# Seeding of the two score PSUM buffers with the softmax shift: which engine seeds which buffer, and what each seed waits for

A Trainium2 kernel in raw Bass, reviewed for correctness before it was run.

## The reference

~~~python
import numpy as np
import jax
import jax.numpy as jnp
def _softmax(x, axis=-1):
    return jax.nn.softmax(x, axis=axis)
def _gelu(x):
    return jax.nn.gelu(x, approximate=True)
def _silu(x):
    return jax.nn.silu(x)
def _sigmoid(x):
    return jax.nn.sigmoid(x)
def _layernorm(x, axis=-1, eps=1e-05):
    m = jnp.mean(x, axis=axis, keepdims=True)
    v = jnp.var(x, axis=axis, keepdims=True)
    return (x - m) / jnp.sqrt(v + eps)
def _scatter_add(tgt, idx, src, axis=0):
    return tgt.at[idx].add(src)
def _segment_sum(src, seg, n):
    return jax.ops.segment_sum(src, seg, n)
kernel_name = 'mk_xattn_ffn_d1_seqx_r4_ae9dfa'
def setup_inputs(seed: int=0):
    np.random.seed(seed)
    _w = jnp.asarray
    def _rec_inputs():
        import jax
        import jax.numpy as jnp
        _rk = jax.random.key(seed)
        x = -0.0002928 + 1 * jax.random.normal(jax.random.fold_in(_rk, 1), (1, 2048, 256), jnp.float32)
        _lenS = 2048 - jax.random.randint(jax.random.fold_in(_rk, 7), (1,), 0, max(1, 2048 // 4) + 1, jnp.int32)
        _lenS2 = 1601 - jax.random.randint(jax.random.fold_in(_rk, 8), (1,), 0, max(1, 1601 // 4) + 1, jnp.int32)
        _ctx_768P = jax.random.normal(jax.random.fold_in(_rk, 11), (1, 16, 192), jnp.float32)
        _ctx_768c = jax.random.dirichlet(jax.random.fold_in(_rk, 511), 0.3 * jnp.ones((16,), jnp.float32), (1, 1601))
        _ctx_768t = jnp.einsum('bsk,bkd->bsd', _ctx_768c, _ctx_768P)
        _ctx_768t = _ctx_768t * jax.lax.rsqrt(jnp.mean(jnp.square(_ctx_768t)) + 1e-12) * 0.953939
        ctx_768 = 2.09791e-05 + 1.00001 * (_ctx_768t + 0.3 * jax.random.normal(jax.random.fold_in(_rk, 611), (1, 1601, 192), jnp.float32))
        _validS = jnp.arange(2048)[None, :] < _lenS[:, None]
        _validS2 = jnp.arange(1601)[None, :] < _lenS2[:, None]
        _causal = jnp.tril(jnp.ones((2048, 2048), dtype=bool))
        mask_BxS2_bf1 = jnp.ones((1, 1601), dtype=bool)
        return (x, ctx_768, mask_BxS2_bf1)
    x, ctx_768, mask_BxS2_bf1 = _rec_inputs()
    def _L0_xattn_setup():
        import jax, jax.numpy as jnp
        import numpy as np
        import math
        B, N, M = (4, 256, 256)
        DIM, CTX_DIM = (256, 192)
        HEADS, DIM_HEAD = (16, 64)
        INNER = HEADS * DIM_HEAD
        def layer_norm(t, g, eps=1e-05):
            mean = jnp.mean(t, axis=-1, keepdims=True)
            var = jnp.mean((t - mean) ** 2, axis=-1, keepdims=True)
            return (t - mean) * jax.lax.rsqrt(var + eps) * g
        key = jax.random.key(seed)
        ks = jax.random.split(key, 8)
        return {'x': jax.random.normal(ks[0], (B, N, DIM), jnp.float32), 'context': jax.random.normal(ks[1], (B, M, CTX_DIM), jnp.float32), 'mask': jnp.ones((B, M), dtype=bool), 'g_norm': jnp.ones((DIM,), jnp.float32), 'null_kv': jax.random.normal(ks[2], (2, DIM_HEAD), jnp.float32), 'Wq': jax.random.normal(ks[3], (DIM, INNER), jnp.float32) * DIM ** (-0.5), 'Wkv': jax.random.normal(ks[4], (CTX_DIM, 2 * INNER), jnp.float32) * CTX_DIM ** (-0.5), 'Wout': jax.random.normal(ks[5], (INNER, DIM), jnp.float32) * INNER ** (-0.5), 'g_out': jnp.ones((DIM,), jnp.float32)}
    _L0_xattn_all = _L0_xattn_setup()
    _L0_xattn_in = {k: v for k, v in _L0_xattn_all.items() if k in ('g_norm', 'null_kv', 'Wq', 'Wkv', 'Wout', 'g_out')}
    del _L0_xattn_all
    def _L0_ffn_setup():
        import jax, jax.numpy as jnp
        import numpy as np
        import math
        D_IN = 256
        FEATURES = (1024, 1024, 256)
        BATCH, SEQ = (8, 512)
        def _conn_dense(kernel_bool, x):
            w = jnp.where(kernel_bool, jnp.float32(1.0), jnp.float32(-1.0))
            return x @ w
        key = jax.random.key(seed)
        kx, kk0, kk1, kk2 = jax.random.split(key, 4)
        x = jax.random.normal(kx, (BATCH, SEQ, D_IN), dtype=jnp.float32)
        k0 = jax.random.randint(kk0, (2 * D_IN, FEATURES[0]), 0, 2).astype(jnp.bool_)
        k1 = jax.random.randint(kk1, (FEATURES[0], FEATURES[1]), 0, 2).astype(jnp.bool_)
        k2 = jax.random.randint(kk2, (FEATURES[1], FEATURES[2]), 0, 2).astype(jnp.bool_)
        s0 = jnp.asarray(1.0 / math.sqrt(2 * D_IN), dtype=jnp.float32)
        s1 = jnp.asarray(1.0 / math.sqrt(FEATURES[0]), dtype=jnp.float32)
        s2 = jnp.asarray(1.0 / math.sqrt(FEATURES[1]), dtype=jnp.float32)
        return {'x': x, 'k0': k0, 'k1': k1, 'k2': k2, 's0': s0, 's1': s1, 's2': s2}
    _L0_ffn_all = _L0_ffn_setup()
    _L0_ffn_in = {k: v for k, v in _L0_ffn_all.items() if k in ('k0', 'k1', 'k2', 's0', 's1', 's2')}
    del _L0_ffn_all
    return {'x': x, 'ctx_768': ctx_768, 'mask_BxS2_bf1': mask_BxS2_bf1, 'L0_xattn_g_norm': _L0_xattn_in['g_norm'], 'L0_xattn_null_kv': _L0_xattn_in['null_kv'], 'L0_xattn_Wq': _L0_xattn_in['Wq'], 'L0_xattn_Wkv': _L0_xattn_in['Wkv'], 'L0_xattn_Wout': _L0_xattn_in['Wout'], 'L0_xattn_g_out': _L0_xattn_in['g_out'], 'L0_ffn_k0': _L0_ffn_in['k0'], 'L0_ffn_k1': _L0_ffn_in['k1'], 'L0_ffn_k2': _L0_ffn_in['k2'], 'L0_ffn_s0': _L0_ffn_in['s0'], 'L0_ffn_s1': _L0_ffn_in['s1'], 'L0_ffn_s2': _L0_ffn_in['s2']}
def reference(x, ctx_768, mask_BxS2_bf1, L0_xattn_g_norm, L0_xattn_null_kv, L0_xattn_Wq, L0_xattn_Wkv, L0_xattn_Wout, L0_xattn_g_out, L0_ffn_k0, L0_ffn_k1, L0_ffn_k2, L0_ffn_s0, L0_ffn_s1, L0_ffn_s2):
    import jax
    import jax.numpy as jnp
    def _L0_xattn_ref(x, context, mask, g_norm, null_kv, Wq, Wkv, Wout, g_out):
        import jax, jax.numpy as jnp
        import numpy as np
        import math
        B, N, M = (4, 256, 256)
        DIM, CTX_DIM = (256, 192)
        HEADS, DIM_HEAD = (16, 64)
        INNER = HEADS * DIM_HEAD
        def layer_norm(t, g, eps=1e-05):
            mean = jnp.mean(t, axis=-1, keepdims=True)
            var = jnp.mean((t - mean) ** 2, axis=-1, keepdims=True)
            return (t - mean) * jax.lax.rsqrt(var + eps) * g
        b = x.shape[0]
        scale = DIM_HEAD ** (-0.5)
        sqrt_scale = math.sqrt(scale)
        x = layer_norm(x, g_norm)
        q = x @ Wq
        kv = context @ Wkv
        k, v = jnp.split(kv, 2, axis=-1)
        def to_heads(t):
            return t.reshape(b, t.shape[1], HEADS, DIM_HEAD).transpose(0, 2, 1, 3)
        q, k, v = (to_heads(q), to_heads(k), to_heads(v))
        nk = jnp.broadcast_to(null_kv[0], (b, HEADS, 1, DIM_HEAD))
        nv = jnp.broadcast_to(null_kv[1], (b, HEADS, 1, DIM_HEAD))
        k = jnp.concatenate([nk, k], axis=2)
        v = jnp.concatenate([nv, v], axis=2)
        q = q * sqrt_scale
        k = k * sqrt_scale
        sim = jnp.einsum('bhid,bhjd->bhij', q, k)
        max_neg = -jnp.finfo(sim.dtype).max
        full_mask = jnp.pad(mask, ((0, 0), (1, 0)), constant_values=True)
        sim = jnp.where(full_mask[:, None, None, :], sim, max_neg)
        attn = jax.nn.softmax(sim.astype(jnp.float32), axis=-1).astype(sim.dtype)
        out = jnp.einsum('bhij,bhjd->bhid', attn, v)
        out = out.transpose(0, 2, 1, 3).reshape(b, -1, INNER)
        out = out @ Wout
        return layer_norm(out, g_out)
    def _L0_ffn_ref(x, k0, k1, k2, s0, s1, s2):
        import jax, jax.numpy as jnp
        import numpy as np
        import math
        D_IN = 256
        FEATURES = (1024, 1024, 256)
        BATCH, SEQ = (8, 512)
        def _conn_dense(kernel_bool, x):
            w = jnp.where(kernel_bool, jnp.float32(1.0), jnp.float32(-1.0))
            return x @ w
        h = jnp.concatenate([x, -x], axis=-1)
        h = s0 * _conn_dense(k0, h)
        h = jax.nn.relu(h) * 2
        h = s1 * _conn_dense(k1, h)
        h = jax.nn.relu(h) * 2
        h = s2 * _conn_dense(k2, h)
        return h
    x = x + _L0_xattn_ref(_layernorm(x, axis=-1), ctx_768, mask_BxS2_bf1, L0_xattn_g_norm, L0_xattn_null_kv, L0_xattn_Wq, L0_xattn_Wkv, L0_xattn_Wout, L0_xattn_g_out)
    x = x + _L0_ffn_ref(_layernorm(x, axis=-1), L0_ffn_k0, L0_ffn_k1, L0_ffn_k2, L0_ffn_s0, L0_ffn_s1, L0_ffn_s2)
    return x
_drawn_inputs = setup_inputs
def setup_inputs(seed=0):
    import zlib
    import numpy as np
    out = dict(_drawn_inputs(seed))
    spreads = {'L0_xattn_g_norm': (1.0, 0.2), 'L0_xattn_g_out': (1.0, 0.2)}
    factors = {'L0_xattn_null_kv': 8.0}
    for name, (base, spread) in spreads.items():
        noise = np.random.default_rng([zlib.crc32(name.encode()), seed]).standard_normal(out[name].shape)
        drawn = base * np.exp(spread * noise) if base else spread * noise
        out[name] = jnp.asarray(drawn.astype(out[name].dtype))
    for name, factor in factors.items():
        out[name] = (out[name] * factor).astype(out[name].dtype)
    return out
~~~

## The kernel before

This version failed with a data race:

~~~text
RaceCondition: Single-core race (core 0)
WRITE(ps_s0) without proper synchronization with prior op READ(ps_s0) which is DVE instruction #100, but this WRITE is only synchronized with DVE instructions through #99.
Prior Instruction I-5319 : DVE TensorReduce wait:S[x_made]>=20 out=[dt.float32@mxh_60_set+8:[[32, 128], [16, 2]]] in=[dt.float32@ps_s0_set:[[1024, 128], [512, 2], [1, 512]]] op=AluOpType.max axis=AxisListType.X  update:S[x_free]++1
Current Instruction I-5324 : DVE TensorCopy wait:S[shift_set0]>=16 out=[dt.float32@ps_s0_set:[[1024, 128], [1, 1024]]] in=[dt.float32@shift0_64_set:[[1024, 128], [1, 1024]]]  update:S[seeded0]++1
~~~

Parts that the change does not touch are left out, as marked.

~~~python
from contextlib import ExitStack
import concourse.bass as bass
from concourse import mybir
F32 = mybir.dt.float32
F32R = mybir.dt.float32r
U8 = mybir.dt.uint8
ALU = mybir.AluOpType
ACT = mybir.ActivationFunctionType
AX = mybir.AxisListType
P = 128
SEQ, DIM = 2048, 256
CTX, CDIM = 1601, 192
HEADS, HD = 16, 64
INNER = HEADS * HD
PAIRS = HEADS // 2
QT = SEQ // P
QB, QW = 4, 512
DC = DIM // P
KEYS = CTX + 1
KT = (KEYS + P - 1) // P
KPAD = KT * P
NULL_TILE, NULL_ROW = CTX // P, CTX % P
CAUG = CDIM + 2
C1 = CAUG - P
KCH = KPAD // 4
MXW = 512
MXF = KEYS // MXW
MXR = KEYS - MXF * MXW
MXJ = 4 * MXF + 1
QH = QT // 2
SW = QW // 2
FF = 1024
FK = FF // P
EPS = 1e-5
SCALE = float(HD) ** -0.5
MASKED = -30000.0
STEPS = QB * KT
CYCLES = STEPS // 2
RING = 8
S_BUFS = 2
BY_VECTOR = {QB * PAIRS - 2: (2, 3, 4, 5), QB * PAIRS - 1: (5, 6, 7, 8)}
BY_TENSOR = {b: (12,) for b in range(QB * PAIRS - 1)} | {QB * PAIRS - 1: (11, 12)}
assert STEPS % 2 == 0 and (STEPS - RING // 2) % RING == 0
assert MXF == 3 and 0 < MXR and MXR % 2 == 0 and 4 * MXR <= 512 and KPAD % 4 == 0
CT_N = (KT + 1) // 2
XT_N = QT // 2
V_BESIDE_K = [0, 2, 2, 3]
K_AT, Q_AT, MX_AT, L_AT, C_AT = (4, 5, 6, 10), (11, 14, 18, 24), (22, 3, 9, 16), (9, 15, 22, 2), (17, 18)
RECIP_AT = (11, 17, 24, 4)
HEAD_SA = 8
# ... lines 51 to 80 left out
PLAN_FIRST, X_FIRST, Y_FIRST = plan_pair(True, False)
PLAN, X_PAIR, Y_PAIR = plan_pair(False, False)
PLAN_LAST, X_LAST, Y_LAST = plan_pair(False, True)
# ... lines 84 to 111 left out
HEAD, HEAD_X, HEAD_Y = plan_head()
# ... lines 113 to 138 left out
ROOT, ORDER = plan_chain()
CHAIN_N = len(ORDER)
# ... lines 141 to 144 left out
def xattn_ffn_kernel(nc, x, ctx_in, mask, g_norm, null_kv, wq, wkv, wout, g_out, k0, k1, k2, s0, s1, s2, out):
    v_dram = nc.dram_tensor("v_scratch", [PAIRS, P, KT, P], F32, kind="Internal").ap()
    o_dram = nc.dram_tensor("o_scratch", [PAIRS, P, SEQ], F32, kind="Internal").ap()
    s_dram = nc.dram_tensor("s_scratch", [PAIRS, QB, 2, QW], F32, kind="Internal").ap()
    m_dram = nc.dram_tensor("m_scratch", [PAIRS, QB, 2, QW], F32, kind="Internal").ap()
    r_dram = nc.dram_tensor("r_scratch", [PAIRS, QB, 2, QW], F32, kind="Internal").ap()
    with ExitStack() as es:
        def psum(name, shape):
            return es.enter_context(nc.psum_tensor(name, shape, F32))
        def sem(name):
            return es.enter_context(nc.semaphore(name))
# ... lines 156 to 178 left out
        rowbuf = [sb(f"rowbuf{r}", [8, P]) for r in range(2)]
        at["shift"] = at[""]
        shift = [sb(f"shift{r}", [P, 2, QW]) for r in range(2)]
        s8, r8 = sb("s8", [P, 8]), sb("r8", [P, 8])
        s_sb, rb = sb("s_sb", [P, SW]), sb("rb", [P, QW])
# ... lines 184 to 246 left out
        acc_d = sb("acc_d", [P, 2, QW], region="sum")
        fT = [sb(f"fT{m}", [P, QW], region="shift") for m in range(DC)]
        assert at["late"] <= nc.sbuf_usable_end, (at["late"], nc.sbuf_usable_end)
        yhi = sb("yhi", [P, DC, QW], F32R, region="tail1")
# ... lines 251 to 266 left out
        y0rs = [sb(f"y0rs{r}", [P, 4], region="vp0") for r in range(2)]
        ps_s = [psum(f"ps_s{r}", [P, 2, 512]) for r in range(S_BUFS)]
        ps_o = [psum(f"ps_o{r}", [P, 512]) for r in range(2)]
        ps_x = psum("ps_x", [P, 2, 512])
        ps_tr = ps_c = [ps_s[0][:, g, :] for g in range(2)]
        ps_v = [ps_s[1][:, g, :] for g in range(2)]
        ps_t = ps_o
        ps_f = [ps_x[:, 0, :], ps_x[:, 1, :], ps_s[1][:, 0, :]]
        ps_last = ps_s[1][:, 1, :]
        ld_ctx = [sem(f"ld_ctx{c}") for c in range(3)]
        ld_mask, ld_x, ld_g = sem("ld_mask"), [sem(f"ld_x{c}") for c in range(4)], sem("ld_g")
# ... lines 278 to 286 left out
        tr_made, tr_free = sem("tr_made"), sem("tr_free")
        vh_made, vh_free = sem("vh_made"), sem("vh_free")
        v_stored = [sem(f"v_stored{r}") for r in range(2)]
        ln_stats, ln_var, ln_sd, ln_rs, ln_out = sem("ln_stats"), sem("ln_var"), sem("ln_sd"), sem("ln_rs"), sem("ln_out")
        x_made, x_free = sem("x_made"), sem("x_free")
        y_job_made, y_job_free = sem("y_job_made"), sem("y_job_free")
        w_loaded = [sem(f"w_loaded{u}") for u in range(2)]
        v_loaded = [sem(f"v_loaded{u}") for u in range(2)]
        k_hi, k_lo, q_hi, q_lo = sem("k_hi"), sem("k_lo"), sem("q_hi"), sem("q_lo")
        shift_stored, shift_set = sem("shift_stored"), [sem(f"shift_set{qb}") for qb in range(QB)]
        seeded = [sem(f"seeded{r}") for r in range(S_BUFS)]
        mx_made, row_made = sem("mx_made"), sem("row_made")
        s_made = sem("s_made")
        p_made = sem("p_made")
        pv_done = sem("pv_done")
        sums_p, sums_d = sem("sums_p"), sem("sums_d")
# ... lines 303 to 326 left out
        def x_count(j, pair):
            if pair is None:
                return j
            return X_PAIR * pair[0] + HEAD_X + j
        def head_x(j):
            return ps_s[0] if j % 2 else ps_x
        def y_count(j, pair):
            if pair is None:
# ... lines 335 to 340 left out
        def slot(u, s):
            return (STEPS * u + s) % RING
        FIRST_PAIR, LAST_PAIR = (0, 0, 0), (PAIRS - 1, (PAIRS - 1) // 2, (PAIRS - 1) % 2)
        def after(pair):
# ... lines 345 to 363 left out
        def _(sp):
# ... lines 365 to 391 left out
            def store_v(kt):
                sp.wait_ge(vh_free, 2 * (kt + 1))
                sp.dma_start(v_dram[:, :, kt, :].rearrange("r p d -> p r d"),
                             vsb[kt % 2][:, :].rearrange("p (r d) -> p r d", d=P)).then_inc(v_stored[kt % 2], 16)
# ... lines 396 to 399 left out
            def spread_shift(n, qb):
                b = blocks(n, qb)
                sp.wait_ge(shift_stored, 16 * (b + 1))
                if b >= 2:
                    for r in range(S_BUFS):
                        sp.wait_ge(seeded[r], steps_of_bank(r, b - 1))
                sp.dma_start(shift[qb % 2][:, :, :], m_dram[n, qb].unsqueeze(0).broadcast_to([P, 2, QW])).then_inc(shift_set[qb], 16)
            def set_shift(n, qb):
                store_shift(n, qb)
# ... lines 409 to 445 left out
            def body(pair, plan, first, last):
# ... lines 447 to 452 left out
                if not first:
                    store_o(n - 1, 2)
                    sp.wait_ge(pv_done, RING + STEPS * n)
                if not last:
                    sp.dma_start(vp[nu][:, :, :], v_dram[nn]).then_inc(v_loaded[nu], 16)
# ... lines 458 to 514 left out
        def _(gp):
# ... lines 516 to 539 left out
            def add(n, u, qb, i):
# ... lines 541 to 546 left out
                else:
                    gp.wait_ge(p_made, S_BUFS + STEPS * n + KT * qb + kt + 1)
                    term = prob[:, slot(u, KT * qb + kt), :, :]
                gp.wait_ge(sums_p, sums_until(b) + i - 1)
# ... lines 551 to 599 left out
        def _(act):
            act.sem_inc(p_made, S_BUFS)
            act.sem_inc(f_free, 3)
            def spare(c, j, job, pair):
                at = y_count(j, pair)
                ps = y_bank(c, j, pair)
                if job[0] in "KQ":
                    nxt, _, nu = after(pair)
                    act.wait_ge(y_job_made, at + 1)
                    if job[0] == "K":
                        cols = slice(job[2] * KCH, (job[2] + 1) * KCH)
                        act.activation(kh[nu][:, cols], ps[:, 0:KCH], ACT.Copy).then_inc(k_hi, 1)
                    else:
                        cols = slice(job[2] * QW, (job[2] + 1) * QW)
                        act.activation(qh[nu][:, cols], ps[:, :], ACT.Copy).then_inc(q_hi, 1)
                elif job[0] == "MX":
                    _, dn, qb = job
# ... lines 617 to 619 left out
                    if b >= 2:
                        act.wait_ge(shift_stored, 16 * (b - 1))
                    act.activation(rowbuf[qb % 2][:, :], ps[0:8, 0:P], ACT.Copy, scale=-1.0).then_inc(row_made, 1)
                    act.wait_ge(row_made, b + 1)
                    act.sem_inc(y_job_free, 1)
                else:
# ... lines 626 to 628 left out
                    if not (is_first(pair) and b == 0):
                        act.wait_ge(s_stored, 32 * b)
                    act.activation(s_sb[:, :], ps[:, 0:SW], ACT.Copy).then_inc(s_copied, 1)
                    act.wait_ge(s_copied, b + 1)
                    act.sem_inc(y_job_free, 1)
            def copy_o(n, qb, first):
                b = blocks(n, qb)
                act.wait_ge(pv_done, RING + KT * (b + 1))
                if not (first and qb < 2):
                    act.wait_ge(o_stored[qb % 2], 16 * (2 * n + qb // 2))
                act.activation(o_sb[qb % 2][:, :], ps_o[qb % 2][:, :], ACT.Copy).then_inc(o_copied, 1)
            def evac_v(h):
                kt, half = h // 2, h % 2
                act.wait_ge(vh_made, h + 1)
                if half == 0 and kt >= 2:
                    act.wait_ge(v_stored[kt % 2], 16 * (kt // 2))
                act.activation(vsb[kt % 2][:, half * 512:(half + 1) * 512], ps_v[h % 2],
                               ACT.Copy).then_inc(vh_free, 1)
            roots = iter(range(4))
            def root():
                c = next(roots)
                act.wait_ge(ln_var, c + 1)
                act.activation(sd[:, 4 * c:4 * c + 4], mv[:, 4 * c:4 * c + 4, 1], ACT.Sqrt, scale=1.0 + EPS,
                               bias=eps2col[:, :]).then_inc(ln_sd, 1)
            act.wait_ge(init, 5)
            act.activation(preload[:, 0:1], epscol[:, :], ACT.Sqrt)
            for n, job in HEAD:
                if job[0] == "CT":
                    i = job[1]
                    tiles = min(2, KT - 2 * i)
                    cols = slice(2 * i * P, (2 * i + tiles) * P)
                    act.wait_ge(tr_made, i + 1)
                    act.activation(cT0[:, cols], ps_tr[i % 2][:, 0:tiles * P], ACT.Copy)
                    act.activation(cT1[:, cols], ps_tr[i % 2][0:C1, 2 * P:(2 + tiles) * P], ACT.Copy).then_inc(tr_free, 1)
                    if i >= CT_N - 2:
                        root()
                elif job[0] == "XT":
                    t = 2 * job[1]
                    i = CT_N + job[1]
                    act.wait_ge(tr_made, i + 1)
                    for c in range(DC):
                        copied = act.activation(xT[:, c, t * P:(t + 2) * P], ps_tr[i % 2][:, c * 2 * P:(c + 1) * 2 * P],
                                                ACT.Copy, scale=gcol[:, c:c + 1])
                    copied.then_inc(tr_free, 1)
                elif job[0] == "V":
                    if job[2]:
                        evac_v(job[1])
                elif job[0] != "SA":
                    spare(0, n, ("MX", 0, 0) if job[0] == "MX" else (job[0], 0, job[1]), None)
                    if job in (("K", 1), ("K", 2)):
                        root()
                    if job == ("K", 3):
                        act.wait_ge(gcol_made, 1)
            def load_ffn_weights(i):
                if i == 0:
                    act.wait_ge(k_lo, 4 * PAIRS)
                    act.wait_ge(q_lo, QB * PAIRS)
                    act.dma_start(k1raw[:, :, :], k1.rearrange("(c p) n -> p c n", p=P)).then_inc(ld_raw, 16)
                elif i == 1:
                    act.dma_start(k0raw[:, :, :], k0.rearrange("(c p) n -> p c n", p=P)).then_inc(ld_raw, 16)
                elif i == 2:
                    act.dma_start(k2raw[:, :, :], k2.rearrange("(c p) n -> p c n", p=P)).then_inc(ld_raw, 16)
                elif i == 3:
                    act.dma_start(wo_sb[:, :, :], wout.rearrange("(c p) n -> p c n", p=P)).then_inc(ld_wo, 16)
                else:
                    act.dma_start(gout[:, :], g_out.unsqueeze(0).broadcast_to([P, DIM])).then_inc(ld_gout, 16)
            def last_sums():
                act.wait_ge(y_job_made, y_count(Y_LAST, LAST_PAIR) + 1)
                act.wait_ge(s_stored, 32 * (QB * PAIRS - 1))
                act.activation(s_sb[:, :], ps_last[:, 0:SW], ACT.Copy).then_inc(s_copied, 1)
            def scale_block_0(r, tiles):
                act.wait_ge(y0_root, 4 * (r + 1))
                for t in tiles:
                    act.activation(y0[:, t, :], (xres if r else y0)[:, t, :], ACT.Identity, bias=y0nm[r][:, t:t + 1],
                                   scale=y0rs[r][:, t:t + 1]).then_inc(y0_scaled, 1)
            def seed(n, s):
                qb, kt = s // KT, s % KT
                if kt < S_BUFS:
                    act.wait_ge(shift_set[qb], 16 * (n + 1))
                act.activation(ps_s[1][:, :, :], shift[qb % 2][:, :, :], ACT.Copy).then_inc(seeded[1], 1)
            def body(pair, plan, first, last):
                n, half, u = pair
                if first:
                    seed(0, 1)
                for c in range(CYCLES):
                    for s in (2 * c, 2 * c + 1):
                        kt = s % KT
                        act.wait_ge(s_made, STEPS * n + s + 1)
                        if s >= RING or not first:
                            old = s - RING if s >= RING else s - RING + STEPS
                            m = n if s >= RING else n - 1
                            act.wait_ge(pv_done, STEPS * n + s + 1)
                            b = blocks(m, old // KT)
                            if old % KT in BY_VECTOR.get(b, ()):
                                act.wait_ge(sums_d, 2 * list(BY_VECTOR).index(b) + 2)
                            elif old % KT in BY_TENSOR[b]:
                                act.wait_ge(y_job_made, y_count(sums_job(plan, m - n, old // KT), pair) + 1)
                            else:
                                act.wait_ge(sums_p, freed_by(b, old % KT))
                        act.activation(prob[:, slot(u, s), :, :], ps_s[s % S_BUFS][:, :, :], ACT.Exp,
                                       bias=keybias[:, kt:kt + 1], scale=SCALE).then_inc(p_made, 1)
                    if c < CYCLES - 1:
                        seed(n, 2 * c + 3)
                    elif not last:
                        seed(n + 1, 1)
                    if c == K_AT[0] and first:
                        for r in range(2):
                            act.wait_ge(v_stored[r], 16 * ((KT + 1 - r) // 2))
                    if c == 0 and not first:
                        copy_o(n - 1, QB - 1, False)
                    for qb in range(QB - 1):
                        if c == (KT * (qb + 1) - 1) // 2 + 1:
                            copy_o(n, qb, first)
                    for j, job in plan[c]["spare"]:
                        spare(c, j, job, pair)
                    if n == PAIRS - 2 and c >= 21:
                        load_ffn_weights(c - 21)
                    if last and c == 1:
                        act.wait_ge(pv_done, RING + STEPS * n)
                        act.dma_start(xres[:, :, :], x[0].rearrange("(t p) d -> p t d", p=P)).then_inc(ld_res, 16)
                    if last and 6 <= c < 6 + FK:
                        act.wait_ge(ld_raw, 48)
                        act.activation(w1[c - 6][:, :], k1raw[:, c - 6, :], ACT.Identity, bias=minus_one[:, :], scale=2.0).then_inc(w1_made, 1)
                    if last and c in (19, 20):
                        scale_block_0(0, range(2 * c - 38, 2 * c - 36))
                    if last and c in (23, 24):
                        scale_block_0(1, range(2 * c - 46, 2 * c - 44))
                if last:
                    for h in range(2):
                        act.wait_ge(t_made, 2 * h + 2)
                        act.activation(yhi[:, :, 2 * h * P:(2 * h + 2) * P], ps_x[:, h, :].rearrange("p (c q) -> p c q", c=DC),
                                       ACT.Copy).then_inc(yhi_made, 2)
                    copy_o(n, QB - 1, False)
                    last_sums()
            act.activation(preload[:, 1:2], epscol[:, :], ACT.Exp)
            act.wait_ge(keybias_made, 2)
            pair_loop(act, body)
            def round_y(b, t):
                act.wait_ge(t_made, turns_before(b) + t + 1)
                act.activation(yhi[:, :, t * P:(t + 1) * P], ps_t[t % 2][:, 0:DIM].rearrange("p (c q) -> p c q", c=DC),
                               ACT.Copy).then_inc(yhi_made, 1)
            def chain(b, k):
                if 4 <= k < 8:
                    round_y(b, k - 4)
            def relu(b, j, scale):
                act.wait_ge(f_made, 18 * b + j + 1)
                act.wait_ge(h_free, 16 * b + j + 1)
                if j % 2:
                    act.activation((h0hi if j < 8 else h1hi)[:, j % 8, :], ps_f[j % 3], ACT.Relu, scale=scale)
                act.activation(hf[j % 2][:, :], ps_f[j % 3], ACT.Relu, scale=scale).then_inc(h_made, 1)
                act.wait_ge(h_made, 16 * b + j + 1)
                act.sem_inc(f_free, 1)
            def tail(b, with_next):
                start = isinstance(b, int) and b == 0
                for m in range(8):
                    relu(b, m, scol[:, 0:1])
                if start:
                    act.wait_ge(sums_p, sums_until(QB * PAIRS))
                for m in range(8):
                    if start and m in (3, 4):
                        half = slice(4 * (m - 3), 4 * (m - 2))
                        act.activation(w2[:, half, :], k2raw[:, half, :], ACT.Identity, bias=minus_one[:, :], scale=2.0).then_inc(w2_made, 1)
                    if with_next:
                        chain(b + 1, m)
                    relu(b, 8 + m, scol[:, 1:2])
                for m in range(DC):
                    j = 16 + m
                    act.wait_ge(f_made, 18 * b + j + 1)
                    act.activation(fT[m][:, :], ps_f[j % 3], ACT.Copy, scale=s2x8[:, :]).then_inc(fT_made, 1)
                    act.wait_ge(fT_made, DC * b + m + 1)
                    act.sem_inc(f_free, 1)
# ... lines 800 to 806 left out
        def _(dve):
# ... lines 808 to 864 left out
            def maxima(j, job, pair, ps):
                dn, qb, i = job
                at = x_count(j, pair)
                if i == 0 and pair is not None or qb:
                    dve.wait_ge(mx_made, blocks(0 if pair is None else pair[0] + dn, qb))
                dve.wait_ge(x_made, at + 1)
                if i < MXJ - 1:
                    dve.reduce_max(mxh[:, :, i // MXF, i % MXF], ps[:, :, 0:MXW], AX.X).then_inc(x_free, 1)
                else:
                    dve.reduce_max(mxh[:, :, :, MXF], ps[:, :, 0:4 * MXR].rearrange("p g (t k) -> p g t k", k=MXR), AX.X).then_inc(x_free, 1)
                if i == MXJ - 1:
                    dve.wait_ge(x_free, at + 1)
                    if pair is None:
                        dve.wait_ge(init, 6)
# ... lines 879 to 888 left out
                dve.wait_ge(o_copied, b + 1)
                dve.wait_ge(norm_done, b)
                dve.tensor_tensor(o_sb[qb % 2][:, :], o_sb[qb % 2][:, :], rb[:, :], ALU.mult).then_inc(norm_done, 1)
            def add_four(n, u, qb):
                b = blocks(n, qb)
                tiles = BY_VECTOR[b]
                first = slot(u, KT * qb + tiles[0])
                dve.wait_ge(p_made, S_BUFS + STEPS * n + KT * qb + tiles[-1] + 1)
                if b == QB * PAIRS - 1:
                    dve.wait_ge(sums_p, sums_until(b))
                for g in range(2):
                    dve.reduce_sum(acc_d[:, g, :], prob[:, first:first + 4, g, :].rearrange("p r q -> p q r"), AX.X).then_inc(sums_d, 1)
            def statistics_of_block_0(i, j):
                at = x_count(j, LAST_PAIR)
                dve.wait_ge(x_made, at + 1)
                dve.wait_ge(pv_done, RING + STEPS * (PAIRS - 1))
                for t in range(2 * i, 2 * i + 2):
                    dve.bn_stats(y0st[:, t, :], ps_x[:, t % 2, 0:DIM]).then_inc(y0_stats, 1)
                dve.wait_ge(y0_stats, 2 * i + 2)
                for t in range(2 * i, 2 * i + 2):
                    dve.tensor_copy(y0[:, t, :], ps_x[:, t % 2, 0:DIM]).then_inc(y0_step, 1)
                for t in range(2 * i, 2 * i + 2):
                    got = dve.bn_aggr(y0mv[0][:, t, :], y0st[:, t, :])
                got.then_inc(y0_var, 1)
                dve.wait_ge(y0_step, 2 * i + 2)
                dve.sem_inc(x_free, 1)
            statistics(0)
            statistics(1)
            normalise(0)
            normalise(1)
            beside_k = {0: lambda: statistics(2), 1: lambda: statistics(3), 2: lambda: normalise(2), 3: lambda: normalise(3)}
            for j, job in HEAD:
                if job[0] == "K":
                    rest_of_keys(job[1], j, None)
                    beside_k[job[1]]()
                elif job[0] == "Q":
                    rest_of_queries(job[1], j, None)
                elif job[0] == "SA":
                    maxima(j, (0,) + job[1:], None, head_x(j))
            def attn_block_0():
                dve.wait_ge(y0_scaled, 4)
                dve.wait_ge(ld_gout, 16)
                dve.wait_ge(ld_res, 16)
                dve.tensor_tensor(y0[:, :, :], y0[:, :, :], gout[:, :].unsqueeze(1).broadcast_to([P, 4, DIM]), ALU.mult).then_inc(y0_step, 1)
                dve.wait_ge(y0_step, 5)
                dve.tensor_tensor(xres[:, 0:4, :], xres[:, 0:4, :], y0[:, :, :], ALU.add).then_inc(y0_step, 1)
                dve.wait_ge(y0_step, 6)
                for t in range(4):
                    dve.bn_stats(y0st[:, t, :], xres[:, t, :]).then_inc(y0_stats, 1)
                dve.wait_ge(y0_stats, 8)
                for t in range(4):
                    got = dve.bn_aggr(y0mv[1][:, t, :], y0st[:, t, :])
                got.then_inc(y0_var, 1)
            def split_small_weights():
                dve.wait_ge(ld_raw, 48)
                dve.wait_ge(ld_g, 48)
                dve.wait_ge(pv_done, RING + STEPS * (PAIRS - 1))
                dve.tensor_scalar(s2x8[:, :], scol[:, 2:3], 8.0, None, ALU.mult).then_inc(s2_made, 1)
                for q in range(4):
                    cols = slice(q * DIM, (q + 1) * DIM)
                    dve.tensor_tensor(w0[:, :, cols], k0raw[:, 0:DC, cols], k0raw[:, DC:2 * DC, cols], ALU.subtract).then_inc(w0_made, 1)
            def seed(n, s):
                qb, kt = s // KT, s % KT
                if kt < S_BUFS:
                    dve.wait_ge(shift_set[qb], 16 * (n + 1))
                if n or s:
                    dve.wait_ge(p_made, STEPS * n + s + 1)
                dve.tensor_copy(ps_s[0][:, :, :], shift[qb % 2][:, :, :]).then_inc(seeded[0], 1)
            def body(pair, plan, first, last):
                n, half, u = pair
                if first:
                    seed(0, 0)
                for c in range(CYCLES):
                    for j, job in plan[c]["pre"]:
                        maxima(j, job, pair, ps_x)
                    for j, job in plan[c - 1]["spare"] if c else []:
                        if job[0] == "K":
                            rest_of_keys(job[2], j, pair)
                        elif job[0] == "Q":
                            rest_of_queries(job[2], j, pair)
                    for j, job in plan[c]["post"]:
                        maxima(j, job, pair, ps_x)
                    if c < CYCLES - 1:
                        seed(n, 2 * c + 2)
                    elif not last:
                        seed(n + 1, 0)
                    if last and c == C_AT[0]:
                        add_four(n, u, 2)
                    for j, i in plan[c]["C"]:
                        statistics_of_block_0(i, j)
                    for qb in range(QB):
                        if RECIP_AT[qb] == c and not (first and qb == 3):
                            invert(n - 1 if qb == 3 else n, qb, first and qb == 0)
                    if last and c == 18:
                        split_small_weights()
                    if last and c == 20:
                        attn_block_0()
                    if last and c == 24:
                        add_four(n, u, 3)
            pair_loop(dve, body)
            def chain(b, k):
                base = CHAIN_N * (b - 1)
                def step(instruction, key):
                    instruction.then_inc(cstep, 1)
                    dve.wait_ge(cstep, base + ORDER[key])
                if k < 4:
                    i = k
                    dve.wait_ge(c_made, 4 * (b - 1) + i + 1)
                    step(dve.bn_stats(cst[i % 2][:, 0, :], ps_c[i % 2][:, 0:DIM]), ("A1", i))
                    dve.sem_inc(stood, 1)
                    dve.bn_aggr(cmv[i % 2][:, 0, :], cst[i % 2][:, 0, :]).then_inc(cv_made, 1)
                if 1 <= k < 5:
                    i = k - 1
                    dve.wait_ge(crs_made, 8 * (b - 1) + ROOT[("A", i)] + 1)
                    dve.tensor_scalar(attn[i % 2][:, :], ps_c[i % 2][:, 0:DIM], cmv[i % 2][:, 0, 0:1], crs[i % 2][:, 0:1],
                                      ALU.subtract, ALU.mult).then_inc(c_free, 1)
                    dve.wait_ge(c_free, 2 + 4 * (b - 1) + i + 1)
                    step(dve.tensor_tensor(attn[i % 2][:, :], attn[i % 2][:, :], gout[:, :], ALU.mult), ("B2", i))
                    xr = xres[:, bass.ds(4 * b + i, 1), :].rearrange("p a d -> p (a d)")
                    step(dve.tensor_tensor(xr, xr, attn[i % 2][:, :], ALU.add), ("B3", i))
                    dve.sem_inc(stood, 1)
                    step(dve.bn_stats(cst[i % 2][:, 1, :], xr), ("B4", i))
                    dve.sem_inc(stood, 1)
                    dve.bn_aggr(cmv[i % 2][:, 1, :], cst[i % 2][:, 1, :]).then_inc(cv_made, 1)
                if 2 <= k < 6:
                    i = k - 2
                    dve.wait_ge(crs_made, 8 * (b - 1) + ROOT[("B", i)] + 1)
                    xr = xres[:, bass.ds(4 * b + i, 1), :].rearrange("p a d -> p (a d)")
                    if i >= 2:
                        dve.wait_ge(t_made, turns_before(b) + i - 1)
                    dve.tensor_scalar(ysb[i % 2][:, :], xr, cmv[i % 2][:, 1, 0:1], crs[i % 2][:, 1:2],
                                      ALU.subtract, ALU.mult).then_inc(y_made, 1)
                if 4 <= k < 8:
                    rest_of_y(b, k - 4)
            def rest_of_y(b, t):
                dve.wait_ge(yhi_made, 4 * b + t + 1)
                dve.tensor_tensor(ylo[:, :, t * P:(t + 1) * P], ps_t[t % 2][:, 0:DIM].rearrange("p (c q) -> p c q", c=DC),
                                  yhi[:, :, t * P:(t + 1) * P].bitcast(F32), ALU.subtract).then_inc(y_split, 1)
                dve.wait_ge(y_split, 4 * b + t + 1)
                dve.sem_inc(t_free, 1)
            for h in range(2):
                dve.wait_ge(yhi_made, 2 * h + 2)
                dve.tensor_tensor(ylo[:, :, 2 * h * P:(2 * h + 2) * P], ps_x[:, h, :].rearrange("p (c q) -> p c q", c=DC),
                                  yhi[:, :, 2 * h * P:(2 * h + 2) * P].bitcast(F32), ALU.subtract).then_inc(y_split, 2)
            dve.wait_ge(y_split, 4)
            dve.sem_inc(t_free, 4)
            def split(b, j):
                hi, lo = (h0hi, h0lo) if j < 8 else (h1hi, h1lo)
                dve.wait_ge(h_made, 16 * b + j + 1)
                if j % 2 == 0:
                    dve.tensor_copy(hi[:, j % 8, :], hf[j % 2][:, :]).then_inc(split_step, 1)
# ... lines 1040 to 1078 left out
        def _(pe):
# ... lines 1080 to 1085 left out
            def project_v(h, part):
                kt, half = h // 2, h % 2
                keys, cols = slice(kt * P, (kt + 1) * P), slice(half * 512, (half + 1) * 512)
                if part == 0:
# ... lines 1090 to 1092 left out
                    if h >= 2:
                        pe.wait_ge(vh_free, h - 1)
                    pe.matmul(ps_v[h % 2], cT0[:, keys], wv0[:, cols], start=True, stop=False)
                else:
# ... lines 1097 to 1115 left out
            def attn_out_0(i, j):
                pe.wait_ge(x_free, x_count(j, LAST_PAIR))
                if i == 0:
                    pe.wait_ge(ot_loaded, 16)
# ... lines 1120 to 1183 left out
            for n, job in HEAD:
# ... lines 1185 to 1210 left out
                elif job[0] == "SA":
                    if n == 1:
                        pe.wait_ge(tr_free, CT_N + XT_N)
                    if n >= 2:
                        pe.wait_ge(x_free, n - 1)
                    maxima(n, (0,) + job[1:], None, head_x(n))
                else:
                    spare(0, n, ("MX", 0, 0) if job[0] == "MX" else (job[0], 0, job[1]), None)
            pe.wait_ge(vh_free, 2 * KT)
            pe.wait_ge(tr_free, CT_N + XT_N)
            def scores(n, u, s):
                qb, kt = s // KT, s % KT
                qs, ks = slice(qb * QW, (qb + 1) * QW), slice(kt * P, (kt + 1) * P)
                pe.wait_ge(seeded[s % S_BUFS], CYCLES * n + s // 2 + 1)
                for left, right in ((kh[u], qh[u]), (kl[u], qh[u]), (kh[u], ql[u])):
                    for g in range(2):
                        last = pe.matmul(ps_s[s % S_BUFS][:, g, :], left[rows(g), ks], right[rows(g), qs],
                                         start=False, stop=(right is ql[u]), skip_group_check=True)
                last.then_inc(s_made, 1)
            def values(n, u, s, plan, pair):
                qb, kt = s // KT, s % KT
                if kt == 0:
                    pe.wait_ge(y_job_free, y_count(y_before(plan, s), pair))
                    if qb >= 2 or not is_first(pair):
                        pe.wait_ge(o_copied, blocks(n, qb) - 1)
                pe.wait_ge(p_made, S_BUFS + STEPS * n + s + 1)
                for g in range(2):
                    last = pe.matmul(ps_o[qb % 2][rows(g), :], vp[u][:, kt, rows(g)], prob[:, slot(u, s), g, :],
                                     start=(kt == 0), stop=(kt == KT - 1))
                last.then_inc(pv_done, 1)
            def last_sums(u):
                b = QB * PAIRS - 1
                pe.wait_ge(sums_p, sums_until(b + 1))
                pe.wait_ge(sums_d, 4)
                terms = [acc[(QB - 1) % 2], acc_d] + [prob[:, slot(u, STEPS - KT + kt), :, :] for kt in BY_TENSOR[b]]
                for i, term in enumerate(terms):
                    for q in range(4):
# ... lines 1248 to 1250 left out
            def turn_block_0():
                pe.wait_ge(x_free, x_count(X_LAST, LAST_PAIR))
                pe.wait_ge(y0_scaled, 8)
                for t in range(4):
# ... lines 1255 to 1258 left out
            def body(pair, plan, first, last):
# ... lines 1260 to 1262 left out
                for c in range(CYCLES):
                    for j, job in plan[c]["pre"]:
                        pe.wait_ge(x_free, x_count(j, pair))
                        maxima(j, job, pair, ps_x)
                    scores(n, u, 2 * c)
                    scores(n, u, 2 * c + 1)
                    for j, job in plan[c]["post"]:
                        pe.wait_ge(x_free, x_count(j, pair))
                        maxima(j, job, pair, ps_x)
                    for j, i in plan[c]["C"]:
# ... lines 1273 to 1278 left out
                    elif not first:
                        for s in (STEPS - 2, STEPS - 1):
                            values(n - 1, 1 - u, s, plan, pair)
                    for j, job in plan[c]["spare"]:
                        spare(c, j, job, pair)
                if last:
                    turn_block_0()
                    for s in (STEPS - 2, STEPS - 1):
                        values(n, u, s, plan, pair)
                    last_sums(u)
# ... lines 1289 to 1359 left out
_INS = ["x", "ctx_768", "mask_BxS2_bf1", "L0_xattn_g_norm", "L0_xattn_null_kv", "L0_xattn_Wq", "L0_xattn_Wkv",
        "L0_xattn_Wout", "L0_xattn_g_out", "L0_ffn_k0", "L0_ffn_k1", "L0_ffn_k2", "L0_ffn_s0", "L0_ffn_s1", "L0_ffn_s2"]
def kernel(**inputs):
# ... lines 1363 to 1367 left out
    for name in _INS:
# ... lines 1369 to 1372 left out
        args.append(nc.dram_tensor(f"in_{name}", a.shape, mybir.dt.from_np(a.dtype), kind="ExternalInput").ap())
    out = nc.dram_tensor("out", (1, SEQ, DIM), F32, kind="ExternalOutput").ap()
# ... lines 1375 to 1378 left out
~~~

## The change

Each score tile starts from the negated row maximum, copied into PSUM, and the score matmuls accumulate onto it. The change gives the even-step buffer `ps_s[0]` to ScalarE and the odd-step buffer `ps_s[1]` to VectorE. Every seed now waits explicitly for the last reader of its buffer. That reader is the `Exp` two steps earlier or, for the first two seeds, the prologue work that borrowed the same banks.

~~~diff
--- before.py
+++ after.py
@@ -704,13 +704,17 @@
             def seed(n, s):
                 qb, kt = s // KT, s % KT
                 if kt < S_BUFS:
                     act.wait_ge(shift_set[qb], 16 * (n + 1))
-                act.activation(ps_s[1][:, :, :], shift[qb % 2][:, :, :], ACT.Copy).then_inc(seeded[1], 1)
+                if n or s:
+                    act.wait_ge(p_made, STEPS * n + s + 1)
+                else:
+                    act.wait_ge(x_free, HEAD_X)
+                act.activation(ps_s[0][:, :, :], shift[qb % 2][:, :, :], ACT.Copy).then_inc(seeded[0], 1)
             def body(pair, plan, first, last):
                 n, half, u = pair
                 if first:
-                    seed(0, 1)
+                    seed(0, 0)
                 for c in range(CYCLES):
                     for s in (2 * c, 2 * c + 1):
                         kt = s % KT
                         act.wait_ge(s_made, STEPS * n + s + 1)
@@ -727,11 +731,11 @@
                                 act.wait_ge(sums_p, freed_by(b, old % KT))
                         act.activation(prob[:, slot(u, s), :, :], ps_s[s % S_BUFS][:, :, :], ACT.Exp,
                                        bias=keybias[:, kt:kt + 1], scale=SCALE).then_inc(p_made, 1)
                     if c < CYCLES - 1:
-                        seed(n, 2 * c + 3)
+                        seed(n, 2 * c + 2)
                     elif not last:
-                        seed(n + 1, 1)
+                        seed(n + 1, 0)
                     if c == K_AT[0] and first:
                         for r in range(2):
                             act.wait_ge(v_stored[r], 16 * ((KT + 1 - r) // 2))
                     if c == 0 and not first:
@@ -950,15 +954,17 @@
             def seed(n, s):
                 qb, kt = s // KT, s % KT
                 if kt < S_BUFS:
                     dve.wait_ge(shift_set[qb], 16 * (n + 1))
-                if n or s:
+                if n or s > 1:
                     dve.wait_ge(p_made, STEPS * n + s + 1)
-                dve.tensor_copy(ps_s[0][:, :, :], shift[qb % 2][:, :, :]).then_inc(seeded[0], 1)
+                else:
+                    dve.wait_ge(vh_free, 2 * KT)
+                dve.tensor_copy(ps_s[1][:, :, :], shift[qb % 2][:, :, :]).then_inc(seeded[1], 1)
             def body(pair, plan, first, last):
                 n, half, u = pair
                 if first:
-                    seed(0, 0)
+                    seed(0, 1)
                 for c in range(CYCLES):
                     for j, job in plan[c]["pre"]:
                         maxima(j, job, pair, ps_x)
                     for j, job in plan[c - 1]["spare"] if c else []:
@@ -968,11 +974,11 @@
                             rest_of_queries(job[2], j, pair)
                     for j, job in plan[c]["post"]:
                         maxima(j, job, pair, ps_x)
                     if c < CYCLES - 1:
-                        seed(n, 2 * c + 2)
+                        seed(n, 2 * c + 3)
                     elif not last:
-                        seed(n + 1, 0)
+                        seed(n + 1, 1)
                     if last and c == C_AT[0]:
                         add_four(n, u, 2)
                     for j, i in plan[c]["C"]:
                         statistics_of_block_0(i, j)
~~~

## The check

The check is the build for the chip, then a run in the instruction-level simulator with its race detector on. The run must end, and the outputs must be finite and agree with the reference within bounds. The ways it can end:

A. it passes
B. a data race: two accesses to the same memory (SBUF, PSUM or DRAM) that nothing orders, a PSUM bank conflict among them
C. a semaphore race: a wait that different increments can meet, or an increment or clear that is not ordered with a wait and can change what the wait sees
D. deadlock or hang: instructions wait on each other for ever, whether the build finds the cycle, the simulator stops, or the run times out
E. NaN or inf turns up in an output or on the way
F. wrong values: finite, but they differ from the reference by more than the check allows
G. a read of memory that was never written or still holds another tile's data, or an access out of bounds
H. the build refuses the kernel: no space, an operand or instruction that the hardware rules do not allow, or a check of the builder such as low-precision accumulation
I. the chip stops the program with an error

## The review, before the run

Constants used: KT = 13, STEPS = 52, CYCLES = 26, MXJ = 13. The old report fixes the prologue. `x_made>=20` with `mxh+8` is job 19, which is 13 jobs of block 0 and then i = 6 of block 1. With `HEAD_SA = 8` this gives HEAD_X = 21.

**First seed of `ps_s[0]` (ScalarE).**
- Earlier users are the transposes (`ps_tr`, read by ScalarE) and the odd SA jobs (`head_x`, read by VectorE).
- `act.wait_ge(x_free, HEAD_X)` covers job 19, the read in the old report. Only DVE increments `x_free`, in order.
- PE's matmuls are covered through `x_made`. ScalarE's own `ps_tr` reads are covered because PE waits `tr_free, CT_N + XT_N` before SA job 1.
- No cycle: ScalarE has left HEAD, and DVE's 21 jobs need nothing from ScalarE's body.

**First seed of `ps_s[1]` (VectorE).**
- Earlier users are V matmuls evacuated by `evac_v`. There are 26 increments of `vh_free`, and the wait is `2 * KT` = 26.
- PE's writes come before them through `vh_made`.

**Steady state.**
- `p_made` starts at 2, and Exp(s) brings it to 2 + 52n + s + 1. The wait `STEPS * n + s + 1` is therefore exactly Exp(s-2), the last reader.
- ScalarE seeds 2c+2 after Exp(2c+1) and waits only for Exp(2c).
- VectorE seeds 2c+3 and waits for Exp(2c+1).
- At the pair boundary, seed(n+1, 0) needs 52(n+1)+1, which is Exp(50). Seed(n+1, 1) needs Exp(51). Both match.
- `if n or s > 1` sends only (0,1) to the else branch. `n` is a Python integer, since `BY_TENSOR[b]` is indexed with it.

**Counts on `seeded`.** Each semaphore has one producer, with 26 increments per pair. PE waits `CYCLES * n + s // 2 + 1`, so the counts match.

**`shift` reuse.**
- Each bank meets kt = 0 or kt = 1 once per block, so each engine waits `shift_set[qb]` once per block.
- `spread_shift` waits on both `seeded` semaphores, which still count per bank. The body of `steps_of_bank` is not shown.
- `fT` overlays `shift`. ScalarE's write follows VectorE's last read through `seeded[1]`, PE and `s_made`.

**Deadlock.**
- Each step is seeded in the same cycle as before. The new dependency is that DVE in cycle c waits for Exp(2c+1) rather than Exp(2c).
- Exp(33) in c = 16 needs the L job from PE's c = 15. That job needs the Q job of c = 14, which DVE frees in c = 15. This is safe.
- Exp(7) in c = 3 needs L at c = 2. This is safe.
- In the last pair, `add_four` at c = 17 follows seed(37), which waits for Exp(35). Exp(36), the first user of those slots, is in c = 18. This is safe.
- `statistics_of_block_0` and `attn_block_0` come after that cycle's seed, so PE can still run the next scores.

**Written bits.**
- Scores use `start=False`. The Trainium skill's "PSUM — Partial Sum Buffer" says engine writes leave the bits alone, and a matmul adds only where the bit is set.
- The last prologue matmuls in `ps_s[0]` are job 19, which writes 512 full columns in both banks. The narrow 264-column job (i = 12) is job 12 and lands in `ps_x`.
- The V matmuls fill both banks of `ps_s[1]`. All bits are therefore set, and no `start=True` touches these banks until the scores are finished.

**Banks.** Each `ps_s[r]` is two whole 2 KiB banks. ScalarE and VectorE seed different banks, and every PE access is behind `seeded`.

**Dtypes and numerics.** Seeds are fp32 in and out, legal for PSUM writes from either engine. The shift is the negated row maximum, SCALE = 0.125 matches the reference, and `Copy` does not change the values.

**Least trusted place.** The old run stopped at the first seed, so nothing from there to the end of the pair loop and tail has been seen under the race detector in this form. `steps_of_bank`, `y_bank` and SP's order are not shown. A race there is the main remaining risk.

Chances: A 70%, B 13%, C 2%, D 6%, E 1%, F 5%, G 1%, H 1%, I 1%.

Forecast: A

## The result

The version deadlocked.

~~~text
DeadlockException: Deadlock detected!
simulate(): machine quiescent with 6 timeline(s) still parked — deadlock:
  core 0 I-14036: parked on SemWait { wait: SyncWait { sync_type: semaphore, id: 139, ant_name: Some("y_job_free"), wait_mode: sem_ge_imm, wait_value: Some(118), wait_reg: None }, receive_overhead_ns: 12 }
  core 0 I-1875: parked on SemWait { wait: SyncWait { sync_type: semaphore, id: 158, ant_name: Some("p_made"), wait_mode: sem_ge_imm, wait_value: Some(359), wait_reg: None }, receive_overhead_ns: 8 }
  core 0 I-4520: parked on SemWait { wait: SyncWait { sync_type: semaphore, id: 147, ant_name: Some("q_lo"), wait_mode: sem_ge_imm, wait_value: Some(32), wait_reg: None }, receive_overhead_ns: 4 }
  core 0 I-7261: parked on SemWait { wait: SyncWait { sync_type: semaphore, id: 158, ant_name: Some("p_made"), wait_mode: sem_ge_imm, wait_value: Some(360), wait_reg: None }, receive_overhead_ns: 7 }
  core 0 I-7263: parked on DeviceAcquire { device: Engine { engine: DVE, component: WAIT_STAGE }, role: OTHER, parts: DeviceParts { mask: 65535, mode: 0 } }
  core 0 I-739: parked on SemWait { wait: SyncWait { sync_type: semaphore, id: 163, ant_name: Some("s_copied"), wait_mode: sem_ge_imm, wait_value: Some(27), wait_reg: None }, receive_overhead_ns: 0 }
  Core 0: ACT waits for DVE, DVE waits for ACT.
  Core 0: ACT is stuck at I-4520 (DMACopy, kernel.py:686): q_lo (Sem147) is 31 and must be >= 32. DVE I-7285 (TensorTensor, kernel.py:866) would add 1, but comes 15 instructions after I-7261, where DVE is stuck.
  Core 0: DVE is stuck at I-7261 (TensorCopy, kernel.py:962): p_made (Sem158) is 358 and must be >= 360. ACT I-4524 (Activation, kernel.py:732) would add 1, but comes 2 instructions after I-4520, where ACT is stuck; 59 more instructions would add to it.
  Core 0: SP is stuck at I-739 (DMACopy, kernel.py:414): s_copied (Sem163) is 26 and must be >= 27. ACT I-4538 (Activation, kernel.py:631) would add 1, but comes 10 instructions after I-4520, where ACT is stuck; 5 more instructions would add to it.
  Core 0: PE is stuck at I-14036 (EventSemaphore, just before kernel.py:1188): y_job_free (Sem139) is 117 and must be >= 118. ACT I-4535 (EventSemaphore, just before kernel.py:631) would add 1, but comes 8 instructions after I-4520, where ACT is stuck; 9 more instructions would add to it.
  Core 0: PL is stuck at I-1875 (EventSemaphore, just before kernel.py:552): p_made (Sem158) is 358 and must be >= 359. ACT I-4524 (Activation, kernel.py:732) would add 1, but comes 2 instructions after I-4520, where ACT is stuck; 59 more instructions would add to it.
~~~

## The repair

A later version passed the same check. Against the failing version:

~~~diff
--- before.py
+++ after.py
@@ -39,19 +39,19 @@
 RING = 8
 S_BUFS = 2
 BY_VECTOR = {QB * PAIRS - 2: (2, 3, 4, 5), QB * PAIRS - 1: (5, 6, 7, 8)}
 BY_TENSOR = {b: (12,) for b in range(QB * PAIRS - 1)} | {QB * PAIRS - 1: (11, 12)}
 assert STEPS % 2 == 0 and (STEPS - RING // 2) % RING == 0
 assert MXF == 3 and 0 < MXR and MXR % 2 == 0 and 4 * MXR <= 512 and KPAD % 4 == 0
 CT_N = (KT + 1) // 2
 XT_N = QT // 2
 V_BESIDE_K = [0, 2, 2, 3]
-K_AT, Q_AT, MX_AT, L_AT, C_AT = (4, 5, 6, 10), (11, 14, 18, 24), (22, 3, 9, 16), (9, 15, 22, 2), (17, 18)
+K_AT, Q_AT, MX_AT, L_AT, C_AT = (4, 5, 6, 10), (11, 14, 18, 19), (22, 3, 9, 16), (9, 15, 22, 2), (17, 18)
 RECIP_AT = (11, 17, 24, 4)
 HEAD_SA = 8
 def plan_pair(first, last):
     plan = [{"pre": [], "post": [], "C": [], "spare": []} for _ in range(CYCLES)]
     stream = [(0, qb, j) for qb in range(1, QB) for j in range(MXJ)][HEAD_SA:]
     if not last:
         stream += [(1, 0, j) for j in range(MXJ)] + [(1, 1, j) for j in range(HEAD_SA)]
     x = 0
     for c in range(CYCLES):
~~~

## Why

**Where each engine stops.** `p_made` starts at 2, through `act.sem_inc(p_made, S_BUFS)`. Each `Exp` adds one, with STEPS = 52 and CYCLES = 26. The value 358 means 356 finished steps, and 356 = 52·6 + 44. Pair 6 has therefore finished steps 0 to 43, which end with ScalarE's cycle 21. Pair 6 is `PAIRS - 2`.

- ScalarE, cycle 21 of pair 6: after the two `Exp`, the seed and the spare jobs comes `if n == PAIRS - 2 and c >= 21:` with `load_ffn_weights(c - 21)`. For i = 0 this waits `act.wait_ge(q_lo, QB * PAIRS)`, that is 32, and the tool finds 31. Behind it in ScalarE's order stand `Exp(44)` and `Exp(45)` of cycle 22 and the spare jobs of cycles 22 to 25.
- VectorE, cycle 22 of pair 6: 360 = 312 + 47 + 1, so it is at `seed(n, 2 * c + 3)` with s = 47. It needs `Exp(45)`. Behind it stands the split that adds the last `q_lo`, I-7285, 15 instructions later.

**The fault.** `Q_AT` is `(11, 14, 18, 24)`, so the fourth query job of a pair is a spare job of cycle 24. ScalarE writes `qh` for it there. VectorE runs `plan[c - 1]["spare"]`, so it finishes that job in cycle 25. Yet ScalarE demands all 32 query splits in cycle 21. Three jobs of pair 6 are done (28 + 3 = 31), and the fourth lies behind the wait in ScalarE's own order as well as VectorE's. ScalarE waits for VectorE's cycle 25, and VectorE, in cycle 22, waits for ScalarE's cycle 22.

PE (`y_job_free`), SP (`s_copied`) and the Pool engine (`p_made` 359, step 44) need ScalarE instructions behind I-4520. They are consequences.

**The change did not create this.** The old version has the same `Q_AT` and the same wait. There VectorE would seed s = 46 in cycle 22 and need `Exp(44)`, also behind ScalarE's wait. The race ended that run at the first seed, so this stop was never reached; that the old version also hangs is read from the code, not run.

**The repair.** Only the last entry of `Q_AT` moves, from 24 to 19. ScalarE now copies the fourth query block in cycle 19, and VectorE splits it in cycle 20, ahead of that cycle's seed. The seed before it is s = 41, which waits for 354, that is `Exp(39)` in ScalarE's cycle 19. The last `q_lo` thus needs no seed wait on anything past cycle 19, and the wait in cycle 21 can be met. The wait stays, so the load still follows the last query split. This is a cure, and the later version passed. The printed repair leaves the swapped seeds as they are.

**Not settled.** Only the first lines of `plan_pair` are shown, and the body of `rest_of_queries` is not shown. That an entry of `Q_AT` is a cycle number, and that the split follows ScalarE's copy, is inferred from `K_AT[0]`, the `spare` branches, the counts and the repair. The source line where PE stopped is not shown either.

## On a chip

It would hang on a chip too: each engine runs its own stream, and neither of the two semaphores can reach its value. The Trainium skill's "DMA: Bandwidth & Descriptors" says a DMA's semaphore wait is held by the issuing sequencer, so the load stops ScalarE's stream. Its "Debugging Trainium Hangs" lists unsatisfiable semaphore waits as a cause of hangs; no chip run is shown.

## The review in hindsight

The review looked for deadlock only along the waits the change had added: "Each step is seeded in the same cycle as before. The new dependency is that DVE in cycle c waits for Exp(2c+1) rather than Exp(2c)." That assumed the rest of the schedule was already free of cycles. The old run could not support this, since it had stopped at the first seed.

The review stated that limit itself: "nothing from there to the end of the pair loop and tail has been seen under the race detector in this form". It then named a race there as the main remaining risk and gave D 6%.

The evidence was printed. The review read `Q_AT` as cycle numbers when it placed a query job at c = 14. The same tuple ends in 24. ScalarE's body calls `load_ffn_weights(c - 21)` from cycle 21 of pair `PAIRS - 2`, and the first call waits `act.wait_ge(q_lo, QB * PAIRS)`. Comparing 21 with 24, plus one cycle for VectorE's `plan[c - 1]["spare"]`, shows the wait standing ahead of its own producer.

The review's account of the seeds held up: the run passed the first seed and went on into pair 6 with no race reported.

## What to carry to other kernels

When an earlier run stopped early, everything after that point is untested by that run, unchanged lines included, so hunt there for deadlock as well as for races. For every wait on a total count placed in the middle of a loop, find the trip that makes the last increment and check that nothing this increment needs, on any engine, stands behind that wait or behind a wait for something that does. Do this for waits that occur only in one special trip, such as a prefetch in the last pair but one. A semaphore wait ahead of a DMA holds the issuing engine's later compute.
